# A change to a kernel

A Trainium2 kernel in raw Bass. Each change is traced through the code before it is run; then its result is given, and at the end why.

## The inputs

From the reference program:

~~~python
kernel_name = 'mk_gnn_preln_d1_gnn_r8_429d09'
_drawn_inputs = setup_inputs
def setup_inputs(seed: int=0):
    np.random.seed(seed)
    _w = jnp.asarray
    def _rec_inputs():
        import jax
        import jax.numpy as jnp
        _gk = jax.random.key(seed)
        x = -8.776e-05 + 1 * jax.random.normal(jax.random.fold_in(_gk, 1), (6250, 256), jnp.float32)
        _s = jax.random.randint(jax.random.fold_in(_gk, 2), (100000,), 0, 6250, jnp.int32)
        _d = jax.random.randint(jax.random.fold_in(_gk, 3), (100000,), 0, 6250, jnp.int32)
        _loop = jnp.arange(6250, dtype=jnp.int32)
        src = jnp.concatenate([_s, _d, _loop])
        dst = jnp.concatenate([_d, _s, _loop])
        _o = jnp.argsort(dst, stable=True)
        src = src[_o]
        dst = dst[_o]
        edge_type_8 = jax.random.randint(jax.random.fold_in(_gk, 12), (206250,), 0, 8, jnp.int32)
        return (x, src, dst, edge_type_8)
    x, src, dst, edge_type_8 = _rec_inputs()
    def _L0_gnn_setup():
        import jax, jax.numpy as jnp
        import numpy as np
        N_NODES = 2500
        N_EDGES = 80000
        D = 256
        N_RELS = 8
        N_BASES = 4
        LN_EPS = 1e-05
        key = jax.random.key(seed)
        ks = jax.random.split(key, 8)
        node_feats = jax.random.normal(ks[0], (N_NODES, D), dtype=jnp.float32)
        src = jax.random.randint(ks[1], (N_EDGES,), 0, N_NODES, dtype=jnp.int32)
        dst = jax.random.randint(ks[2], (N_EDGES,), 0, N_NODES, dtype=jnp.int32)
        edge_types = jax.random.randint(ks[3], (N_EDGES,), 0, N_RELS, dtype=jnp.int32)
        basis = jax.random.normal(ks[4], (N_BASES, D, D), dtype=jnp.float32) * (1.0 / np.sqrt(D))
        comp = jax.random.normal(ks[5], (N_RELS, N_BASES), dtype=jnp.float32) * (1.0 / np.sqrt(N_BASES))
        loop_w = jax.random.normal(ks[6], (D, D), dtype=jnp.float32) * (1.0 / np.sqrt(D))
        h_bias = jnp.zeros((D,), dtype=jnp.float32)
        ln_gamma = jnp.ones((D,), dtype=jnp.float32)
        ln_beta = jnp.zeros((D,), dtype=jnp.float32)
        return {'node_feats': node_feats, 'src': src, 'dst': dst, 'edge_types': edge_types, 'basis': basis, 'comp': comp, 'loop_w': loop_w, 'h_bias': h_bias, 'ln_gamma': ln_gamma, 'ln_beta': ln_beta}
    _L0_gnn_all = _L0_gnn_setup()
    _L0_gnn_in = {k: v for k, v in _L0_gnn_all.items() if k in ('basis', 'comp', 'loop_w', 'h_bias', 'ln_gamma', 'ln_beta')}
    del _L0_gnn_all
    return {'x': x, 'src': src, 'dst': dst, 'edge_type_8': edge_type_8, 'L0_gnn_basis': _L0_gnn_in['basis'], 'L0_gnn_comp': _L0_gnn_in['comp'], 'L0_gnn_loop_w': _L0_gnn_in['loop_w'], 'L0_gnn_h_bias': _L0_gnn_in['h_bias'], 'L0_gnn_ln_gamma': _L0_gnn_in['ln_gamma'], 'L0_gnn_ln_beta': _L0_gnn_in['ln_beta']}
def setup_inputs(seed=0):
    import zlib
    import numpy as np
    out = dict(_drawn_inputs(seed))
    spreads = {'L0_gnn_h_bias': (0.0, 0.567), 'L0_gnn_ln_gamma': (1.0, 0.2), 'L0_gnn_ln_beta': (0.0, 0.1)}
    factors = {}
    for name, (base, spread) in spreads.items():
        noise = np.random.default_rng([zlib.crc32(name.encode()), seed]).standard_normal(out[name].shape)
        drawn = base * np.exp(spread * noise) if base else spread * noise
        out[name] = jnp.asarray(drawn.astype(out[name].dtype))
    for name, factor in factors.items():
        out[name] = (out[name] * factor).astype(out[name].dtype)
    return out
~~~

## The kernel

This version passes the check below. Parts that the changes do not touch are left out, as marked.

~~~python
from contextlib import ExitStack
import numpy as np
import concourse.bass as bass
from concourse import mybir
F32 = mybir.dt.float32
I32 = mybir.dt.int32
U8 = mybir.dt.uint8
ALU = mybir.AluOpType
ACT = mybir.ActivationFunctionType
AX = mybir.AxisListType.X
P = 128
EPS = 1e-5
def build_rgcn(nc, x, src, dst, etype, basis, comp, loop_w, h_bias, ln_gamma, ln_beta, out):
    N, D = x.shape
    E = src.shape[0]
# ... lines 16 to 19 left out
    GT = 6
    SG = 11
    WIN = 32
    STEP = 2 * P
    ST = SG * GT
    NG = -(-E // (GT * P))
    NT = NG * GT
    S_LAST = N // STEP
    LAST_G = NG - S_LAST * SG
    LAST_T = -(-E // P) - (NG - 1) * GT
    assert 0 < LAST_G <= SG and ST <= P
# ... lines 31 to 34 left out
    assert SETTLED_LAST == 1 and LAST_G > 3
# ... lines 36 to 41 left out
    LOADS = 32
# ... lines 43 to 58 left out
    assert NDC == len(DVE_STEPS) and len(AHEAD_STEPS) == CHUNKS and all(COL_TILES[i][0] < LAST_G and COL_TILES[i][1] < LAST_T - 1 for i in EARLY)
    OFF = 16
# ... lines 61 to 65 left out
    assert LAST_G < SG and COL0 < S_LAST - 1 and GS + 2 == SG
# ... lines 67 to 81 left out
    row_table = nc.dram_tensor("row_table", [S_LAST, P], I32, kind="Internal").ap()
    agg_table = nc.dram_tensor("agg_table", [AGG_ROWS, DB], F32, kind="Internal").ap()
    ctx = ExitStack()
    with ctx:
# ... lines 86 to 94 left out
        NW = (S_LAST + 1) * SG
# ... lines 96 to 119 left out
        dloc = sb("dloc", [P, NG, GT])
        room = early[:, 3 * NW:3 * NW + NG]
        offs = early[:, 4 * NW:4 * NW + NG]
        offs_i = sb("offs_i", [1, (S_LAST + 1) * OFF], I32)
# ... lines 124 to 155 left out
        row_at = hT_mem[0:S_LAST, rows_end:rows_end + P].bitcast(I32)
# ... lines 157 to 291 left out
        def tiles_in(groups, j):
            return LAST_T if groups < SG and j == groups - 1 else GT
        def pool_tiles(s, j):
            tiles = range(tiles_in(LAST_G, j) if isinstance(s, int) and s == S_LAST else GT)
            if isinstance(s, int) and s < COL0:
                return tiles
            if isinstance(s, int) and s == S_LAST:
                return [t for t in tiles if j < LAST_G and (j, t) not in [COL_TILES[i] for i in EARLY]]
# ... lines 300 to 305 left out
        def with_columns(s):
            return not isinstance(s, int) or COL0 <= s < S_LAST
        def with_turn(s, n):
            return with_columns(s) or (n == 0 and isinstance(s, int) and s == S_LAST)
        def copies_ahead(s):
            return not isinstance(s, int) or BUILD <= s < S_LAST
# ... lines 312 to 323 left out
        def last_of(q):
            return 0 if q == REST else S_LAST - 1
# ... lines 326 to 342 left out
        def sp_load_nt(sp, q, row, rows):
            sp.dma_start(x_nt[q][0:rows, :], x[bass.ds(row, rows), :]).then_inc(s_ld[q], 16)
            sp.dma_start(h_nt[q][0:rows, :], h_table[bass.ds(row, rows), :]).then_inc(s_ld[q], 16)
        def sp_store_nt(sp, q, k, row, rows):
            sp.wait_ge(s_res[q], k + 1)
            sp.dma_start(out[bass.ds(row, rows), :], y_nt[q][0:rows, :]).then_inc(s_out[q], 16)
# ... lines 349 to 358 left out
        def _(sp):
# ... lines 360 to 383 left out
            sp.dma_start(row_at[:, :], src[0:S_LAST * ST * P].rearrange("(s t e) -> s t e", t=ST, e=P)[
# ... lines 385 to 400 left out
            def list_rows(s):
                sp.dma_start(row_now[0:1, :], row_table[bass.ds(s, 1), :]).then_inc(s_rnow, 16)
            def edges(s, tile, e0, n):
                j, t = tile
                at = s * (ST * P) + ((j * GT + t) * P + e0)
                return src[bass.ds(at, n)].rearrange("(a e) -> a e", a=1)
# ... lines 407 to 415 left out
            def fetch_rows(s, first, last):
                j, t = SP_TILE
                for p0 in range(first, last, LOADS):
                    _, at = nc.values_load_multi_w_load_instructions(
                        row_now[0:1, p0:p0 + LOADS], engines=[mybir.EngineType.SP], min_val=0,
                        max_val=(N - 1) * ROW_B,
                        skip_runtime_bounds_check_because="the copy that uses it checks its own bounds")
                    for i in range(LOADS):
                        p = p0 + i
                        sp.dma_start(gath_b[p:p + 1, j, t, :],
                                     h_bytes[bass.ds(at[i], ROW_B)].rearrange("(a e) -> a e", a=1)
# ... lines 427 to 432 left out
            with sp.If(windows):
# ... lines 434 to 465 left out
                with nc.Fori(COL0, S_LAST - 1, engines=[mybir.EngineType.SP], hint_back_edge=True) as s:
                    superstep(s, True)
                superstep(S_LAST - 1, False)
                store_and_load(1, S_LAST - 1)
                for q, rows in PAIR:
                    sp_store_nt(sp, q, S_LAST - 1, (S_LAST - 1) * STEP + q * P, rows)
                sp_store_nt(sp, REST, 0, NPAIR * STEP, REST_N)
            with sp.Else():
# ... lines 474 to 477 left out
                def load_sums(q, row, rows):
                    sp.dma_start(agg_nt[q][0:rows, :], agg_table[bass.ds(row, rows), :]).then_inc(g_ld[q], 16)
# ... lines 480 to 486 left out
        def _(pool):
# ... lines 488 to 504 left out
            pool.iota(iota_i[:, :], pattern=[[-STEP, S_LAST + 1], [0, SG]], base=STEP, channel_multiplier=0)
            pool.memset(least[:, :, 0:SETTLED_LAST], 0.0)
            pool.memset(least[:, 0:S_LAST, SETTLED_LAST:SETTLED], 0.0)
            pool.memset(least[:, S_LAST, SETTLED_LAST:SG], float(STEP))
            pool.memset(least[:, 0:S_LAST, SETTLED:SG], float(STEP)).then_inc(s_const, 1)
            def gather(table, to, index, semaphore):
                pool.indirect_dma_start(to, None, table,
                                        bass.IndirectOffsetOnAxis(ap=index, axis=0)).then_inc(semaphore, 16)
# ... lines 513 to 521 left out
            def superstep(s, groups):
                for j in range(groups):
                    if j >= GS:
                        hold(pool, s_agg, s * SG + (j - BACK + 1))
                    elif j + BACK in range(GS, SG) and not (isinstance(s, int) and s == 1):
# ... lines 527 to 531 left out
                    for t in pool_tiles(s, j):
                        rows = REST_E if groups < SG and j == groups - 1 and t == LAST_T - 1 and REST_E else P
                        c = j * GT + t
                        gather(h_table, rows_at(s, j)[0:rows, t, :], src_now[0:rows, c:c + 1], s_gath[j])
            with pool.If(windows):
                for s in range(1, COL0):
                    superstep(s, SG)
                with nc.Fori(COL0, S_LAST, engines=[mybir.EngineType.Pool], hint_back_edge=True) as s:
                    superstep(s, SG)
                superstep(S_LAST, LAST_G)
            with pool.Else():
                first_rows_in(pool)
                pool.wait_ge(g_clear, 16)
                with pool.Fori(0, NT) as k:
# ... lines 546 to 548 left out
                    pool.indirect_dma_start(
                        agg_table, bass.IndirectOffsetOnAxis(ap=g_dst_i, axis=0), g_sums, None,
# ... lines 551 to 570 left out
        def _(pe):
            pe.wait_ge(s_const, 3)
            for i, (part, n, b0, nb) in enumerate(batches):
# ... lines 574 to 581 left out
                if i == ends[1] + 1:
                    pe.wait_ge(s_trc, ends[1])
                    nc.tensor.matmul(p_out[REST][:, 0:NG], ones[0:1, :],
# ... lines 585 to 594 left out
            def group(s, j, groups):
                g = s * SG + j
                tiles = tiles_in(groups, j)
# ... lines 598 to 642 left out
            def turn_before(s, j):
                for n, (at, tiles) in enumerate(TURNS):
                    if j == at and with_turn(s, n):
# ... lines 646 to 649 left out
                        elif isinstance(s, int) and s == S_LAST:
# ... lines 651 to 653 left out
            def superstep(s, groups):
                first = isinstance(s, int) and s == 0
                for j in range(groups):
# ... lines 657 to 661 left out
                    group(s, j, groups)
                    if groups < SG and j == 0:
                        for q, rows in LAST_TILES:
                            pe_transpose_h(pe, q, last_of(q), rows)
                    for q in range(0 if first or groups < SG else 2):
# ... lines 667 to 672 left out
                    if groups < SG and j in LAST_STEPS:
                        q, rows = LAST_TILES[LAST_STEPS.index(j)]
                        if q == REST:
                            pe.wait_ge(s_ev, (S_LAST - COL0) * NEV + 1)
# ... lines 677 to 680 left out
            with pe.If(windows):
# ... lines 682 to 684 left out
                with nc.Fori(COL0, S_LAST, engines=[mybir.EngineType.PE], hint_back_edge=True) as s:
                    superstep(s, SG)
                superstep(S_LAST, LAST_G)
                pe.wait_ge(s_flush, NG)
# ... lines 689 to 734 left out
        def _(act):
# ... lines 736 to 787 left out
            def stage(s, j0, j1):
                c0, n = j0 * GT, (j1 - j0) * GT
                nc.scalar.copy(src_now[:, c0:c0 + n], srcT[:, bass.ds(s * ST + c0, n)]).then_inc(s_stage, 1)
# ... lines 791 to 809 left out
            def copy_chunk(listed, i, c, semaphore):
                _, at = nc.values_load_multi_w_load_instructions(
                    listed, engines=[mybir.EngineType.Activation], min_val=0,
                    max_val=N - 1, skip_runtime_bounds_check_because="the copy that uses it checks its own bounds")
                for k in range(LOADS):
                    if k % FUSE == 0:
                        for a in at[k:k + FUSE]:
                            act.lower_ap(hT[:, :, bass.ds(a, 1)])
                    e = c * LOADS + k
                    done = nc.scalar.copy(gT[i][:, :, e:e + 1], hT[:, :, bass.ds(at[k], 1)])
                done.then_inc(semaphore, 1)
            def copy_columns(s, first, last):
                if first == 0:
                    hold(act, s_colsa, (s - COL0) * 48 + 48)
                for n in range(first, last):
                    i, c = ACT_CHUNKS[n]
                    copy_chunk(col_act[0:1, n * LOADS:(n + 1) * LOADS], i, c, s_cola)
            def copy_ahead(s, first, last):
                if first == 0:
                    hold(act, s_nexta, (s - COL0) * 16 + 32)
                for c in range(first, last):
# ... lines 831 to 852 left out
            def superstep(s, after):
                copy_columns(s, 0, 2)
                act_copy_h(act, 0, s - 1, P)
                act_copy_h(act, 1, s - 1, P)
                copy_columns(s, 2, 7)
                stage_half(s, 0, GT, after)
                act_gelu(act, 0, s - 1, P)
                copy_columns(s, 7, 8)
                act_std(act, 0, s - 1, P)
                copy_columns(s, 8, 9)
                act_affine(act, 0, s - 1, P, True)
                copy_columns(s, 9, NAC)
# ... lines 865 to 894 left out
            with act.If(windows):
# ... lines 896 to 899 left out
                with nc.Fori(COL0, S_LAST - 1, engines=[mybir.EngineType.Activation], hint_back_edge=True) as s:
                    superstep(s, SG)
                superstep(S_LAST - 1, LAST_G)
# ... lines 903 to 911 left out
            with act.Else():
                first_rows_in(act)
                nc.scalar.copy(g_src, srcT[:, 0:1]).then_inc(g_staged, 1)
                with act.Fori(0, NT) as k:
# ... lines 916 to 919 left out
                    nc.scalar.copy(g_src, srcT[:, bass.ds(k + 1, 1)]).then_inc(g_staged, 1)
# ... lines 921 to 944 left out
        def dve_scale(dve, q, k, rows):
            dve.wait_ge(s_nrm[q], k * 5 + 3)
            nc.vector.reciprocal(rstd_nt[q][0:rows, :], rstd_nt[q][0:rows, :]).then_inc(s_nrm[q], 1)
            dve.wait_ge(s_nrm[q], k * 5 + 4)
            nc.vector.scalar_tensor_tensor(out=nmr_nt[q][0:rows, :], in0=mv_nt[q][0:rows, 0:1], scalar=-1.0,
                                           in1=rstd_nt[q][0:rows, :], op0=ALU.mult, op1=ALU.mult
                                           ).then_inc(s_nrm[q], 1)
# ... lines 952 to 959 left out
        def _(dve):
            def statistics(i, steps, bn, mv, rows, r, data):
                if i:
                    dve.wait_ge(steps, bn_steps(i))
                for n in range(r):
                    last = nc.vector.bn_stats(bn[0:rows, n, :], data[0:rows, n, :])
                last.then_inc(steps, 1)
                dve.wait_ge(steps, bn_steps(i) + 1)
                for n in range(r):
                    last = nc.vector.bn_aggr(mv[i % 2][0:rows, n, :], bn[0:rows, n, :])
                last.then_inc(steps, 1)
            def scales(i, steps, done, std, inv, nmr, mv, rows, r):
                dve.wait_ge(std, i + 1)
                nc.vector.reciprocal(inv[0:rows, 0:r], inv[0:rows, 0:r]).then_inc(steps, 1)
                dve.wait_ge(steps, done + 1)
                nc.vector.scalar_tensor_tensor(out=nmr[0:rows, 0:r], in0=mv[i % 2][0:rows, 0:r, 0], scalar=-1.0,
                                               in1=inv[0:rows, 0:r], op0=ALU.mult, op1=ALU.mult).then_inc(steps, 1)
            def scale_chunk(i, done):
                rows, r = (REST_N, 1) if i == 0 else (P, CR)
                slot = (i - 1) % XS
                scales(i, s_bn, done, s_std, rstd[slot], nmr[slot], mv, rows, r)
            def copy_batches(first, last):
                for i in range(first, last + 1):
                    part, n, b0, nb = batches[i]
                    dve.wait_ge(s_tr, i + 1)
                    nc.vector.tensor_copy(listT[n][:, b0 * P:(b0 + nb) * P],
                                          tr_bank(i)[:, 0:nb * P]).then_inc(s_trc, 1)
            dve.wait_ge(s_xr, 16)
            statistics(0, s_bn, bn, mv, REST_N, 1, xr[:, :].rearrange("p (r d) -> p r d", r=1))
            dve.wait_ge(s_const, 6)
            nc.vector.tensor_copy(step_base[:, :], iota_i[:, :]).then_inc(s_const, 1)
            comp_b = comp_sb[:, :, :].rearrange("p r b -> p b r")
            def relations(s):
                if not (isinstance(s, int) and s == 0):
                    dve.wait_ge(s_coef, s * 3)
                nc.vector.tensor_tensor(typ_is[:, 0:ST, :],
                                        typT[:, bass.ds(s * ST, ST)].unsqueeze(2).to_broadcast([P, ST, NR]),
                                        w_rel.unsqueeze(1).to_broadcast([P, ST, NR]),
                                        ALU.is_equal).then_inc(s_coef, 1)
                dve.wait_ge(s_coef, s * 3 + 1)
                nc.vector.tensor_tensor(typ_comp[:, 0:ST, :, :],
                                        typ_is[:, 0:ST, :].unsqueeze(2).to_broadcast([P, ST, NB, NR]),
                                        w_comp.unsqueeze(1).to_broadcast([P, ST, NB, NR]),
                                        ALU.mult).then_inc(s_coef, 1)
            def coefficients(s):
                if not (isinstance(s, int) and s == 0):
                    dve.wait_ge(s_M, s * SG)
                dve.wait_ge(s_coef, s * 3 + 2)
                nc.vector.tensor_reduce(w_coef.rearrange("p t b -> p (t b)"),
                                        typ_comp[:, 0:ST, :, :].rearrange("p t b r -> p (t b) r"),
                                        AX, ALU.add).then_inc(s_coef, 1)
            def make_here(s, j):
                g = s * SG + j
                if not (isinstance(s, int) and s == 0 and j < 2):
                    dve.wait_ge(s_M, g if j == 0 else g - 1)
                nc.vector.tensor_tensor(here[:, j % 2, :, :],
                                        dloc[:, bass.ds(g, 1), :].rearrange("p a t -> p (a t)")
                                        .unsqueeze(2).to_broadcast([P, GT, WIN]),
                                        w_win.unsqueeze(1).to_broadcast([P, GT, WIN]),
                                        ALU.is_equal).then_inc(s_here, 1)
            def make_M(s, j):
                g = s * SG + j
                if j == 0:
                    hold(dve, s_coef, s * 3 + 3)
                if not (isinstance(s, int) and s == 0 and j < MS):
                    hold(dve, s_agg, g - 1 if j < 2 else g - 2)
                dve.wait_ge(s_here, g + 1)
                nc.vector.tensor_tensor(M[:, j % MS, :, :, :],
                                        here[:, j % 2, :, :].unsqueeze(2).to_broadcast([P, GT, NB, WIN]),
                                        w_coef[:, j * GT:(j + 1) * GT, :].unsqueeze(3)
                                        .to_broadcast([P, GT, NB, WIN]), ALU.mult).then_inc(s_M, 1)
            def row_statistics(j):
                dve.wait_ge(s_gath[j], 16 * GT)
                statistics(j, s_bn_g, bn_g, mv_g, P, GT, rows_at(0, j))
            def row_scales(j, done):
                scales(j, s_bn_g, done, s_std_g, rstd_g[j % RS], nmr_g[j % RS], mv_g, P, GT)
            def find_windows():
                dve.wait_ge(s_const, 7)
                dve.wait_ge(s_first, 1)
                nc.vector.tensor_tensor(dloc[:, :, :], dstT[:, 0:NT].rearrange("p (g t) -> p g t", t=GT),
                                        p_out[REST][:, 0:NG].unsqueeze(2).to_broadcast([P, NG, GT]), ALU.subtract)
                nc.vector.tensor_tensor(offs[:, :], p_out[REST][:, 0:NG], step_base[:, 0:NG], ALU.add).then_inc(s_chk, 1)
                dve.wait_ge(s_chk, 1)
# ... lines 1043 to 1051 stand in the diff
                nc.vector.tensor_reduce(lim[:, 1:2], flat, AX, ALU.max)
                nc.vector.tensor_reduce(lim[:, 2:3], room[:, :], AX, ALU.min)
                nc.vector.tensor_reduce(lim[:, 3:4], offs[:, :], AX, ALU.max).then_inc(s_chk, 1)
                dve.wait_ge(s_chk, 3)
                nc.vector.tensor_scalar(okay[:, 0:1], lim[:, 0:1], 0.0, None, ALU.is_ge)
                nc.vector.tensor_scalar(okay[:, 1:2], lim[:, 1:2], float(WIN - 1), None, ALU.is_le)
                nc.vector.tensor_scalar(okay[:, 2:3], lim[:, 2:3], 0.0, None, ALU.is_ge)
                nc.vector.tensor_scalar(okay[:, 3:4], lim[:, 3:4], float(AW - WIN), None, ALU.is_le).then_inc(s_chk, 1)
                for n in range(3):
                    dve.wait_ge(s_chk, 4 + n)
                    nc.vector.tensor_tensor(okay[:, 0:1], okay[:, 0:1], okay[:, n + 1:n + 2], ALU.mult).then_inc(s_chk, 1)
            def set_flag():
                dve.wait_ge(s_cnt, 1)
                nc.vector.tensor_scalar(flag_i[:, :], p_out[0][0:1, 0:1], float(P), None, ALU.is_ge).then_inc(s_flag, 1)
            def scale_rows():
                dve.wait_ge(s_rsrc, 16)
                nc.vector.tensor_scalar(row_at[:, :], row_at[:, :], float(ROW_B), None, ALU.mult).then_inc(s_rscale, 1)
            for c in range(NCHUNK):
                dve.wait_ge(s_x[c % XS], 16 * (c // XS + 1))
                statistics(c + 1, s_bn, bn, mv, P, CR, xc[c % XS])
                scale_chunk(c, bn_steps(c + 1) + 2)
                if c == 1:
                    copy_batches(ends[0] + 1, ends[1])
                if c == 2:
                    find_windows()
                if c == 3:
                    copy_batches(ends[1] + 1, ends[2])
                    set_flag()
                if c == 5:
                    copy_batches(ends[2] + 1, ends[3])
                    scale_rows()
            scale_chunk(NCHUNK, bn_steps(NCHUNK) + 4)
            dve.wait_ge(s_comp, 16)
            dve.wait_ge(s_trc, len(batches) - 1)
            for to, what in ((w_win, iota_win[:, :]), (w_rel, iota_rel[:, :]), (w_comp, comp_b),
                             (w_ones, ones[:, 0:HALVES])):
                nc.vector.tensor_copy(to, what).then_inc(s_ps, 1)
            dve.wait_ge(s_ps, 4)
            relations(0)
            coefficients(0)
            make_here(0, 0)
            make_M(0, 0)
            make_here(0, 1)
            row_statistics(0)
            row_statistics(1)
            row_scales(0, bn_steps(1) + 2)
            make_M(0, 1)
            make_here(0, 2)
            dve.wait_ge(s_par, 16 * 5)
            for to, what in ((w_gamma, gamma_sb[:, :]), (w_beta, beta_sb[:, :])):
                nc.vector.tensor_copy(to, what).then_inc(s_ps, 1)
            dve.wait_ge(s_ps, 6)
            row_statistics(2)
            row_scales(1, bn_steps(2) + 2)
            dve.wait_ge(s_flag, 1)
            windows = dve.value_load(flag_i[0:1, 0:1], min_val=0, max_val=1)
            def flush(s, j, off):
                g = s * SG + j
                if j == 0:
                    hold(dve, s_shift, s * 3 + 3)
                if not (isinstance(s, int) and s == 0 and j == 0):
                    hold(dve, s_flush, g)
                dve.wait_ge(s_agg, g + 1)
                window = acc[:, :, bass.ds(off, WIN)]
                nc.vector.tensor_tensor(window, window,
                                        p_sum[j % MS][:, 0:KB * WIN].rearrange("p (c w) -> p c w", c=KB),
                                        ALU.add).then_inc(s_flush, 1)
            def load_list(s, j):
                if with_columns(s) and j in DVE_STEPS:
                    n = DVE_STEPS.index(j)
                    if n == 0:
                        hold(dve, s_colsd, (s - COL0) * 32 + 32)
                    listed = col_dve[0:1, n * LOADS:(n + 1) * LOADS]
                elif copies_ahead(s) and j in AHEAD_STEPS:
                    n = AHEAD_STEPS.index(j)
                    if n == 0:
                        if isinstance(s, int):
                            dve.wait_ge(s_hTe, BLOCKS)
                        hold(dve, s_nextd, (s - COL0) * 16 + 32)
                    listed = next_dve[0:1, n * LOADS:(n + 1) * LOADS]
                else:
                    return None
                _, at = nc.values_load_multi_w_load_instructions(
                    listed, engines=[mybir.EngineType.DVE], min_val=0, max_val=N - 1,
                    skip_runtime_bounds_check_because="the copy that uses it checks its own bounds")
                return at
            def copy_columns(j, at):
                if at is None:
                    return
                i, c = DVE_CHUNKS[DVE_STEPS.index(j)] if j in DVE_STEPS else (AHEAD_DVE, AHEAD_STEPS.index(j))
                for k in range(LOADS):
                    if k % FUSE == 0:
                        for a in at[k:k + FUSE]:
                            dve.lower_ap(hT[:, :, bass.ds(a, 1)])
                    e = c * LOADS + k
                    last = nc.vector.tensor_tensor(gT[i][:, :, e:e + 1], hT[:, :, bass.ds(at[k], 1)],
                                                   w_ones.unsqueeze(2), ALU.mult)
                last.then_inc(s_cold if j in DVE_STEPS else s_aheadd, 1)
            def keep_rows(s, j):
                for n, (at, tiles) in enumerate(TURNS):
                    if j == at and with_turn(s, n):
                        hold(dve, s_tp, (s - COL0) * NCT + sum(len(t) for _, t in TURNS[:n + 1]))
                        g, t = COL_TILES[tiles[0]]
                        nc.vector.tensor_copy(rows_at(s, g)[:, t:t + len(tiles), :].rearrange("p t d -> p (t d)"),
                                              p_out[REST][:, 0:len(tiles) * D]).then_inc(s_ev, 1)
# ... lines 1157 to 1195 stand in the diff
                        if j == SETTLED + q * APART + 2:
                            dve_norm(dve, q, s - 1, P)
# ... lines 1198 to 1212 stand in the diff
                    superstep(s, SG)
# ... lines 1214 to 1219 stand in the diff
                dve_norm(dve, REST, 0, REST_N)
                dve_scale(dve, REST, 0, REST_N)
                dve_result(dve, REST, 0, REST_N, w_gamma)
            with dve.Else():
                first_rows_in(dve)
                nc.vector.memset(g_zero, 0.0).then_inc(g_zeroed, 1)
                with dve.Fori(0, NT) as k:
                    nc.vector.tensor_copy(g_dst[:, :], dstT[:, bass.ds(k, 1)])
                    nc.vector.tensor_copy(g_wide, dstT[:, bass.ds(k, 1)].to_broadcast([P, P])).then_inc(g_wid, 1)
                    nc.vector.tensor_tensor(g_ti, typT[:, bass.ds(k, 1)].to_broadcast([P, NR]), iota_rel[:, :],
                                            ALU.is_equal).then_inc(g_mk, 1)
                    dve.wait_ge(g_mk, k * 9 + 1)
                    nc.vector.tensor_tensor(g_tc, g_ti.unsqueeze(1).to_broadcast([P, NB, NR]), comp_b,
                                            ALU.mult).then_inc(g_mk, 1)
                    dve.wait_ge(g_mk, k * 9 + 2)
                    nc.vector.tensor_reduce(g_coef[:, :], g_tc, AX, ALU.add).then_inc(g_mk, 1)
                    hold(dve, g_mk, k * 9 + 3)
                    dve.wait_ge(g_tr, k + 1)
                    nc.vector.tensor_scalar(g_same, p_sum[0][:, 0:P], g_dst[:, 0:1], None,
                                            ALU.is_equal).then_inc(g_mk, 1)
                    dve.wait_ge(g_mk, k * 9 + 4)
                    nc.vector.tensor_tensor(g_prev, g_same, below[:, :], ALU.mult).then_inc(g_mk, 1)
                    dve.wait_ge(g_mk, k * 9 + 5)
                    nc.vector.tensor_reduce(g_first[:, 0:1], g_prev, AX, ALU.max)
                    nc.vector.tensor_tensor(g_first[:, 1:2], waste[:, :], g_dst[:, :], ALU.subtract).then_inc(g_mk, 1)
                    dve.wait_ge(g_mk, k * 9 + 6)
                    nc.vector.tensor_tensor(g_first[:, 0:1], g_first[:, 0:1], g_first[:, 1:2], ALU.mult).then_inc(g_mk, 1)
                    dve.wait_ge(g_mk, k * 9 + 7)
                    nc.vector.tensor_tensor(g_dst_i, g_first[:, 0:1], g_dst[:, :], ALU.add).then_inc(g_mk, 1)
                    for b in range(NB):
                        last = nc.vector.tensor_scalar(g_M[:, b, :], g_same, g_coef[:, b:b + 1], None, ALU.mult)
                    last.then_inc(g_mk, 1)
                    hold(dve, g_added, k * 16 + 16)
                def node_tile(q, k, rows):
                    dve_sum(dve, q, k, rows, beta_sb)
                    dve_norm(dve, q, k, rows)
                    dve_scale(dve, q, k, rows)
                    dve_result(dve, q, k, rows, gamma_sb)
                with dve.Fori(0, NPAIR) as i:
                    for q in range(2):
                        node_tile(q, i, P)
                node_tile(REST, 0, REST_N)
_INS = ["x", "src", "dst", "edge_type_8", "L0_gnn_basis", "L0_gnn_comp", "L0_gnn_loop_w", "L0_gnn_h_bias",
        "L0_gnn_ln_gamma", "L0_gnn_ln_beta"]
def kernel(**inputs):
    import numpy as _np
    import concourse.bacc as _bacc
    from concourse import mybir as _mybir
    from concourse.bass_utils import run_bass_kernel_spmd as _run
    nc = _bacc.Bacc("TRN2", target_bir_lowering=False, num_devices=1)
    arrays, args = {}, []
    for name in _INS:
        a = _np.ascontiguousarray(inputs[name])
        arrays[f"in_{name}"] = a
        args.append(nc.dram_tensor(f"in_{name}", a.shape, _mybir.dt.from_np(a.dtype), kind="ExternalInput").ap())
    shape = inputs["x"].shape
    args.append(nc.dram_tensor("out_0", shape, _mybir.dt.from_np(_np.dtype("float32")), kind="ExternalOutput").ap())
    build_rgcn(nc, *args)
    r = _run(nc, [arrays], core_ids=[0])
    return r.results[0]["out_0"]
~~~

## The check

Each version is built for the chip and then run in the instruction-level simulator with its race detector on. The run must end, and the outputs must be finite and agree with the reference within bounds. A version can fail by a data race, a semaphore race, a deadlock, NaN or inf, wrong values, a read of memory that it has not written, or a refusal by the build. The simulator fills memory that was never written with NaN and refuses most reads of bytes that still belong to an earlier tile.

## Change 1, to the kernel above

~~~diff
--- before.py
+++ after.py
@@ -1043,9 +1043,12 @@
                 nc.vector.tensor_tensor(room[:, :], offs[:, :],
                                         least[:, :, :].rearrange("p s j -> p (s j)")[:, 0:NG],
                                         ALU.subtract).then_inc(s_chk, 1)
-                nc.vector.tensor_copy(offs_i[:, 0:S_LAST * OFF].rearrange("p (s j) -> p s j", j=OFF)[:, :, 0:SG],
-                                      offs[0:1, 0:S_LAST * SG].rearrange("p (s j) -> p s j", j=SG))
-                nc.vector.tensor_copy(offs_i[:, S_LAST * OFF:S_LAST * OFF + LAST_G], offs[0:1, S_LAST * SG:NG])
+                full = offs[0:1, 0:S_LAST * SG].rearrange("p (s j) -> p s j", j=SG)
+                nc.vector.tensor_copy(offs_i[:, 0:S_LAST * OFF].rearrange("p (s j) -> p s j", j=OFF)[:, :, 1:SG],
+                                      full[:, :, 0:SG - 1])
+                nc.vector.tensor_copy(offs_i[:, OFF:(S_LAST + 1) * OFF].rearrange("p (s j) -> p s j", j=OFF)[:, :, 0:1],
+                                      full[:, :, SG - 1:SG])
+                nc.vector.tensor_copy(offs_i[:, S_LAST * OFF + 1:S_LAST * OFF + 1 + LAST_G], offs[0:1, S_LAST * SG:NG])
                 dve.wait_ge(s_chk, 2)
                 flat = dloc[:, :, :].rearrange("p g t -> p (g t)")
                 nc.vector.tensor_reduce(lim[:, 0:1], flat, AX, ALU.min)
@@ -1157,39 +1160,35 @@
             def superstep(s, groups):
                 first = isinstance(s, int) and s == 0
                 _, off = nc.values_load_multi_w_load_instructions(
-                    offs_i[0:1, bass.ds(s * OFF, groups)], engines=[mybir.EngineType.DVE],
+                    offs_i[0:1, bass.ds(s * OFF, groups + 1 if groups < SG else SG)], engines=[mybir.EngineType.DVE],
                     min_val=0, max_val=AW - WIN,
                     skip_runtime_bounds_check_because="this branch is taken where all of them are in range")
                 for j in range(groups):
-                    keep_rows(s, j)
-                    if first and 0 < j:
+                    if first and j:
                         if j + 2 < SG:
                             row_statistics(j + 2)
                         if j + 1 < SG:
                             row_scales(j + 1, bn_steps(min(j + 2, SG - 1)) + (2 if j + 2 < SG else 4))
-                        flush(s, j - 1, off[j - 1])
+                    if not first and j == 0:
+                        flush(s - 1, SG - 1, off[0])
+                        make_M(s, 1)
                     if j + 2 < groups:
                         make_M(s, j + 2)
                     elif groups == SG and j == SG - 2:
                         coefficients(s + 1)
-                    if first and j == SG - 1:
+                    elif groups == SG:
                         make_M(s + 1, 0)
-                        flush(s, j, off[j])
                     if groups == SG and j == RELATIONS:
                         relations(s + 1)
                     if j + 3 < groups:
                         make_here(s, j + 3)
                     elif groups == SG:
                         make_here(s + 1, j + 3 - SG)
+                    keep_rows(s, j)
+                    if j:
+                        flush(s, j - 1, off[j])
                     listed = load_list(s, j)
-                    if j == 0:
-                        copy_columns(j, listed)
-                    if not first:
-                        flush(s, j, off[j])
-                        if groups == SG and j == SG - 2:
-                            make_M(s + 1, 0)
-                    if groups == SG and j == SG - 1:
-                        make_M(s + 1, 1)
+                    copy_columns(j, listed)
                     for q in range(0 if first or groups < SG else 2):
                         if j == SETTLED + q * APART + 1:
                             dve_sum(dve, q, s - 1, P, w_beta)
@@ -1198,15 +1197,15 @@
                             dve_scale(dve, q, s - 1, P)
                         if j == SETTLED + q * APART + 3:
                             dve_result(dve, q, s - 1, P, w_gamma)
-                    if j:
-                        copy_columns(j, listed)
                     for q in range(2 if groups < SG else 0):
-                        if j == q + 1:
+                        if j == q + 2:
                             dve_sum(dve, q, s - 1, P, w_beta)
-                        if j == q + 2:
+                        if j == q + 3:
                             dve_norm(dve, q, s - 1, P)
-                        if j == q + 3:
+                        if j == q + 4:
                             dve_scale(dve, q, s - 1, P)
+                if groups < SG:
+                    flush(s, groups - 1, off[groups])
             with dve.If(windows):
                 superstep(0, SG)
                 for s in range(1, COL0):
@@ -1214,6 +1213,7 @@
                 with nc.Fori(COL0, S_LAST, engines=[mybir.EngineType.DVE], hint_back_edge=True) as s:
                     superstep(s, SG)
                 superstep(S_LAST, LAST_G)
+                dve_scale(dve, 1, S_LAST - 1, P)
                 for q in range(2):
                     dve_result(dve, q, S_LAST - 1, P, w_gamma)
                 dve_sum(dve, REST, 0, REST_N, w_beta)
~~~

### Trace

1. The hunks in order.
- Hunk 1 changes the layout of `offs_i`. Entries shift by one slot in each row of 16, and slot 0 of a row takes the last offset of the previous row. Three DVE copies replace two.
- Hunk 2 changes the load of `off` in the last superstep from 5 values to 6; the others still load 11. `flush` moves one step later (in superstep 0 only that of group 10 does), with the offset `off[j]` for group j-1. `make_M(s+1,0)` moves to j=10 and `make_M(s+1,1)` to j=0 of the next superstep. `keep_rows` moves after M and `here`. `copy_columns` comes directly after `load_list`.
- Hunk 3 delays `dve_sum`, `dve_norm` and `dve_scale` of the last superstep by one step and adds a flush after its loop.
- Hunk 4 adds `dve_scale(dve, 1, S_LAST - 1, P)`.

2. Constants. NG = ceil(206250/768) = 269 and S_LAST = 6250//256 = 24. LAST_G = 269 - 264 = 5 and LAST_T = 1612 - 1608 = 4. `offs_i` has 25*16 = 400 entries.

3. Do the copies fill what is read?
- The first writes slots 1..10 of rows 0..23 from `full[:, :, 0:10]`.
- The second covers elements 16..399, which is 24 rows. It writes slot 0 of rows 1..24 from slot 10 of rows 0..23.
- The third writes 385..389 from offsets 264..268.
- Shapes agree (24x10, 24x1, 5) and the destinations are disjoint.
- The source `offs` is ready through `dve.wait_ge(s_chk, 1)`. None of the three increments, so the later counts 2, 3, 4 and 4+n stay. The two old copies also had no increment. Later incrementing DVE instructions and their waits, ending at `s_flag`, stand before the register load.

4. Which loaded slots lack a writer? Superstep 0 loads elements 0..10, and no printed line writes element 0. The value becomes `off[0]`. With s = 0 the line `if not first and j == 0` skips its use, and `if j: flush(s, j - 1, off[j])` uses only off[1..10]. The unwritten int32 word therefore reaches a register that addresses nothing. The runtime bounds check is skipped by the existing argument. NaN fill in an integer word feeds no arithmetic. What remains is whether the load itself is refused; the printed lines do not decide that.

5. Are the used offsets right?
- s=1, j=0: `flush(0, 10, off[0])` takes row 1 slot 0, which is the offset of group 10.
- s=12, j=5: flush(12,4) takes slot 5, the offset of group 4.
- s=24: six values are loaded. Slot 0 serves group 263, off[1..4] serve 264..267, and `flush(s, groups - 1, off[groups])` uses off[5] for group 268.
- Flush counts are 10 in superstep 0, 11 in each of the 23 middle ones (253), and 1+4+1 in the last. The total is 269, which meets `pe.wait_ge(s_flush, NG)`.

6. `here`, two slots.
- At step 8, M(s,10) is made, then here(s+1,0), which waits for s_M >= (s+1)*11. This is met.
- At step 9, here(s+1,1) waits for the same count. Met.
- At step 10, M(s+1,0) is made, then here(s+1,2) waits for (s+1)*11+1. Met by that M.
- At step 0 of the next superstep, M(1) and M(2) are made, then here(3) waits for base+2. Met.
- In superstep 0 the prologue made M0 and M1, so here(3) finds its count of 2. Every wait stands after its producer.

7. M and `w_coef`. `coefficients(s+1)` at step 9 waits for s_M >= (s+1)*11, reached at step 8. M(s+1,0) holds s_coef at (s+1)*3+3, reached at step 9. Its s_agg hold is g-1, so group (s,9) must have completed. M(s+1,1) needs group (s,10), and the flush in front of it already waits for that group. In the last superstep M0 exists from superstep 23, M1 and M2 are made at step 0, M3 at step 1 and M4 at step 2. None is missing or doubled.

8. Does the later flush close a cycle?
- Slots are j % 3 and 11 % 3 = 2. PE group j reuses the bank of j-3 inside a superstep, and j=0,1 reuse the banks of 9 and 10.
- Before DVE step j makes M(j+2), flush(j-2) has been issued. That M needs group j-1 finished, whose bank needs flush(j-4). It is done.
- At the wrap, M(s+1,0) needs group 9, whose bank needs flush(6). Flush(8) stands at step 9.
- PE group (s+1,1) needs flush(s,10), the first flush of step 0. No cycle closes.

9. Is a PSUM bank now overwritten before its flush? Formerly M(j+2) followed flush(j-1), so s_M alone implied the flush of the bank. Now M(j+2) precedes it. PE needs its own wait on `s_flush`; lines 598 to 642 of `group` are left out. The printed code does keep explicit holds on s_agg in `make_M` although the old flush order implied them. This stays an open exposure.

10. Shift of `acc`. flush(s,0), now in step 1, still holds s_shift at s*3+3, and flush(s-1,10) carries j=10, so it does not wait on the shift that needs it. The shift lines are left out. The flush they would wait for is first in step 0, behind nothing of superstep s except the offset load.

11. `keep_rows` and the columns. Before keep_rows(s,j), the DVE now waits for groups up to j-1 at most. The old flush(j-1) required this as well, so no new dependence arises. `copy_columns(j)` no longer follows flush(j). It still follows `keep_rows(s,j)`, whose hold on s_tp covers the transposes of the turns up to j, so the readers of `gT` counted there are finished. The list waits in `load_list` stay in front of the copies.

12. Settled rows. In a middle superstep flush(SETTLED-1) is at step SETTLED, ahead of `dve_sum` at SETTLED+1. In the last one SETTLED_LAST = 1; flush(24,0) is at step 1 and `dve_sum(0)` at step 2. For q=0 sum, norm and scale fall at j=2,3,4. For q=1 sum and norm fall at 3,4, and j=5 does not exist. The added `dve_scale` supplies it before both results, so each chain has one scale.

13. Weighing. The layout, counts, M and `here` order, tail and wait graph hold. The riskiest new access is the load of `offs_i` element 0 at s=0. Its value is closed off by `if not first and j == 0`, while the read itself remains unwritten memory. Second is the PSUM bank reuse, which rests on an unprinted wait. A pass is the likelier forecast, with G as the main alternative.

Verdict before the run: it passes the check (chance of passing: 62 in 100).

### Result

The version read memory that it had not written, or went out of bounds.

~~~text
RuntimeError: Attempt to read data for sbuf tensor offs_i (id: 26) accessed memory that's partially uninitialized
~~~

## Trying a fix

Step 4 found this fault. The message's `offs_i` is partially uninitialized because, at s = 0, the 11-value load covers element 0, which none of the three copies writes. The repair must store an in-range offset there before the load; group 0's offset is available in `offs`.

~~~diff
--- before.py
+++ after.py
@@ -1050,4 +1050,5 @@
                                       full[:, :, SG - 1:SG])
                 nc.vector.tensor_copy(offs_i[:, S_LAST * OFF + 1:S_LAST * OFF + 1 + LAST_G], offs[0:1, S_LAST * SG:NG])
+                nc.vector.tensor_copy(offs_i[:, 0:1], offs[0:1, 0:1])
                 dve.wait_ge(s_chk, 2)
                 flat = dloc[:, :, :].rearrange("p g t -> p (g t)")
~~~

Element 0 now has a writer beside the other copies, covered by the same later waits, so every loaded slot is written. The copy has no increment, overlaps no other destination and leaves the counts alone; `off[0]` stays unused in superstep 0. The remaining risk is a fault hidden behind the load: M now precedes the flush of its PSUM bank, so PE likely needs its own wait on `s_flush` in lines left out. Chance of passing: 77 in 100.

The patched version passed the check.

The run confirms that giving element 0 a writer ends the fault; the patched version was not run on a chip. The patch adds one small DVE copy and leaves the change whole. It gives a defined value to a word that superstep 0 loads and never uses, so it satisfies the check and alters nothing that the kernel computes. "Must store" is too strong: superstep 0 could instead load from element 1 and shift its `off` indices. The forecast's PE wait on `s_flush` is a guess at left-out lines; the run showed no fault there.

## Why change 1 failed

The deciding rule is the check's own: a register load of memory that the version has not written fails, whether or not the value is used. Before the change the first copy filled slots 0 to 10 of rows 0 to 23, so superstep 0 loaded written words.

A chip would not be harmed by this word: `if not first and j == 0` keeps it from any flush, and the runtime bounds check is skipped (not run).

The trace in hindsight. Step 4 found the exact word: "no printed line writes element 0". It then wrote that the printed lines do not decide whether the load is refused. The stated check decides it, since it lists "a read of memory that it has not written" among the failures. Step 13 repeated the mistake by calling the value "closed off" and forecasting a pass while naming the read as unwritten.

Step 9's PSUM exposure is no second fault that the results show: the patched version keeps the same order of `make_M` and `flush` and passes. Step 8 took `MS` as 3 without a printed value. The hold `g - 1 if j < 2 else g - 2` fits 3 but does not state it. The recounts of 269 flushes and 400 entries hold.

To carry over. When a table is shifted by one slot and loaded as a block, check that every loaded element has a writer before its first load, even where its value is never used; this check fails on the read itself.
